# A change to a kernel

A Trainium2 kernel in raw Bass. Each change is traced through the code before it is run; then its result is given, and at the end why.

## The inputs

From the reference program:

~~~python
kernel_name = 'mk_adj_preln_d1_adj_r2_568cc6'
_drawn_inputs = setup_inputs
def setup_inputs(seed: int=0):
    np.random.seed(seed)
    _w = jnp.asarray
    def _rec_inputs():
        import jax
        import jax.numpy as jnp
        _gk = jax.random.key(seed)
        x = 7.22e-05 + 1 * jax.random.normal(jax.random.fold_in(_gk, 1), (4096, 256), jnp.float32)
        _a = jax.random.bernoulli(jax.random.fold_in(_gk, 2), 0.000488281, (4096, 4096))
        _a = jnp.logical_or(_a, jnp.eye(4096, dtype=bool))
        _af = _a.astype(jnp.float32)
        _af = _af * jax.random.uniform(jax.random.fold_in(_gk, 3), (4096, 4096), jnp.float32, 0.05, 1)
        adj = _af
        return (x, adj)
    x, adj = _rec_inputs()
    def _L0_gnn_setup():
        import jax, jax.numpy as jnp
        import numpy as np
        N = 8192
        F_IN = 256
        F_OUT = 256
        key = jax.random.key(seed)
        k = jax.random.split(key, 6)
        h = jax.random.normal(k[0], (N, F_IN), dtype=jnp.float32)
        adj = jax.random.uniform(k[1], (N, N), dtype=jnp.float32)
        W_neigh = jax.random.normal(k[2], (F_OUT, F_IN), dtype=jnp.float32) * (1.0 / np.sqrt(F_IN))
        b_neigh = jax.random.normal(k[3], (F_OUT,), dtype=jnp.float32) * 0.01
        W_self = jax.random.normal(k[4], (F_OUT, F_IN), dtype=jnp.float32) * (1.0 / np.sqrt(F_IN))
        b_self = jax.random.normal(k[5], (F_OUT,), dtype=jnp.float32) * 0.01
        return {'h': h, 'adj': adj, 'W_neigh': W_neigh, 'b_neigh': b_neigh, 'W_self': W_self, 'b_self': b_self}
    _L0_gnn_all = _L0_gnn_setup()
    _L0_gnn_in = {k: v for k, v in _L0_gnn_all.items() if k in ('W_neigh', 'b_neigh', 'W_self', 'b_self')}
    del _L0_gnn_all
    return {'x': x, 'adj': adj, 'L0_gnn_W_neigh': _L0_gnn_in['W_neigh'], 'L0_gnn_b_neigh': _L0_gnn_in['b_neigh'], 'L0_gnn_W_self': _L0_gnn_in['W_self'], 'L0_gnn_b_self': _L0_gnn_in['b_self']}
def setup_inputs(seed=0):
    import zlib
    import numpy as np
    out = dict(_drawn_inputs(seed))
    spreads = {}
    factors = {'L0_gnn_b_neigh': 8.0, 'L0_gnn_b_self': 8.0}
    for name, (base, spread) in spreads.items():
        noise = np.random.default_rng([zlib.crc32(name.encode()), seed]).standard_normal(out[name].shape)
        drawn = base * np.exp(spread * noise) if base else spread * noise
        out[name] = jnp.asarray(drawn.astype(out[name].dtype))
    for name, factor in factors.items():
        out[name] = (out[name] * factor).astype(out[name].dtype)
    return out
~~~

## The kernel

This version passes the check below.

~~~python
from contextlib import ExitStack
import concourse.bass as bass
from concourse import mybir
P = 128
ALU = mybir.AluOpType
ACT = mybir.ActivationFunctionType
AX = mybir.AxisListType
F32 = mybir.dt.float32
F32R = mybir.dt.float32r
LN_EPS = 1e-5
DEG_EPS = 1e-5
RING = 4
UJ = 2
UI = 4
def gnn_layer(nc, x, adj, wn, ws, bn, bs, out):
    _, T, F = x.shape
    Q, U, _, _, _ = adj.shape
    KC = F // P
    R = UI * P
    S = Q * U
    assert U * UJ == T and Q * UI == T and F == 2 * P and Q % 2 == 0 and Q == 8 and U == 16
    order = [(s % 2, s // 2) for s in range(2 * U)] + [(s // U, s % U) for s in range(2 * U, S)]
    last_unit = [max(s for s in range(S) if order[s][0] == q) for q in range(Q)]
    groups = [(0, 2), (2, 4)] + [(t, t + 4) for t in range(4, T, 4)]
    group_of_pair = [next(g for g, (a, b) in enumerate(groups) if a <= 2 * p < b) for p in range(T // 2)]
    turn_at = [32, 39, 46] + [16 * q + 8 for q in range(3, Q)]
    weigh_at = [36, 43, 52] + [16 * (q + 1) + 2 for q in range(3, Q)]
    with ExitStack() as ctx:
        def sb(name, shape, dt=F32):
            return ctx.enter_context(nc.sbuf_tensor(name, shape, dt))
        def sem(name):
            return ctx.enter_context(nc.semaphore(name))
        x_sb = sb("x_sb", [P, T, F])
        h_hi = sb("h_hi", [P, T, F], F32R)
        h_lo = sb("h_lo", [P, T, F], F32R)
        adj_raw = sb("adj_raw", [P, RING, UJ, R])
        adj_hi = sb("adj_hi", [P, RING, UJ, R], F32R)
        adj_lo = sb("adj_lo", [P, RING, UJ, R], F32R)
        h_row = sb("h_row", [P, 2, 2, F])
        w_raw = sb("w_raw", [P, KC, 2, F])
        w_hi = sb("w_hi", [P, KC, 2, F], F32R)
        w_lo = sb("w_lo", [P, KC, 2, F], F32R)
        p_hi = sb("p_hi", [P, KC, R], F32R)
        p_lo = sb("p_lo", [P, KC, R], F32R)
        ht_hi = sb("ht_hi", [P, KC, R], F32R)
        ht_lo = sb("ht_lo", [P, KC, R], F32R)
        own = sb("own", [P, UI, F])
        total = sb("total", [P, 2, UJ, R])
        sums = sb("sums", [P, R])
        ones = sb("ones", [P, 1])
        ident = sb("ident", [P, P])
        b_raw = sb("b_raw", [P, 2, F])
        b_sum = sb("b_sum", [P, 1, F])
        stats = sb("stats", [P, T, 6])
        mv = sb("mv", [P, T, 2])
        rstd = sb("rstd", [P, T])
        shift = sb("shift", [P, T])
        consts = sb("consts", [P, 3, 4])
        deg = sb("deg", [P, 2, UI])
        banks = ctx.enter_context(nc.psum_tensor("banks", [P, 8, 512], F32))
        x_parts = [(0, 2), (2, 4), (4, 8), (8, 16), (16, 24), (24, T)]
        s_x = [sem(f"x_loaded{n}") for n in range(len(x_parts))]
        s_w = sem("w_loaded")
        s_b = sem("b_loaded")
        s_raw = [sem(f"adj_raw_loaded{r}") for r in range(RING)]
        s_zero = sem("ident_zeroed")
        s_ident = sem("ident_ready")
        s_ones = sem("ones_ready")
        s_consts = sem("consts_ready")
        s_whi = sem("w_hi_ready")
        s_wlo = sem("w_lo_ready")
        s_bsum = sem("b_sum_ready")
        s_stats = sem("stats_done")
        s_mv = sem("mv_done")
        s_rstd = sem("rstd_step_done")
        s_shift = sem("shift_step_done")
        s_norm = sem("norm_ready")
        s_h = sem("h_pair_ready")
        s_hhi = sem("h_hi_ready")
        s_hlo = sem("h_lo_ready")
        s_hi = sem("adj_hi_ready")
        s_lo = sem("adj_lo_ready")
        s_add = sem("unit_added")
        s_used = sem("adj_unit_used")
        s_half = sem("first_feature_half_complete")
        s_phi = sem("p_hi_ready")
        s_plo = sem("p_lo_ready")
        s_again = sem("h_again_ready")
        s_turned = sem("h_turned")
        s_hthi = sem("ht_hi_ready")
        s_htlo = sem("ht_lo_ready")
        s_own = sem("own_product_done")
        s_owned = sem("own_product_taken")
        s_ownb = sem("own_with_bias")
        s_sums = sem("degree_sums_joined")
        s_summed = sem("degrees_summed")
        s_deg = sem("degree_step_done")
        s_rdeg = sem("rdeg_ready")
        s_weighed = sem("weighed")
        s_joined = sem("rows_joined")
        s_relu = sem("relu_ready")
        s_final = sem("rows_final")
        s_last = sem("last_block_step")
        s_out = sem("out_stored")
        MAIN = [[0, 1], [2, 3]]
        SMALL = [4, 5]
        TURNED = [6, 7]
        SUMMED = 7
        TAIL = [4, 5, 0, 1]
        block = ctx.enter_context(nc.Block())
        @block.sync
        def _(sp):
            def load_x(n):
                a, b = x_parts[n]
                sp.dma_start(x_sb[:, a:b, :], x[:, a:b, :]).then_inc(s_x[n], 16)
            def load_unit(s):
                q, u = order[s]
                if s >= RING:
                    old = s - RING
                    sp.wait_ge(s_hi, old + 1)
                    sp.wait_ge(s_lo, old + 1)
                    sp.wait_ge(s_add, old + 1)
                sp.dma_start(adj_raw[:, s % RING, :, :], adj[q, u, :, :, :]).then_inc(s_raw[s % RING], 16)
            def store_rows(q):
                rows = slice(q * UI, (q + 1) * UI)
                sp.wait_ge(s_final, q + 1)
                sp.dma_start(out[:, rows, :], x_sb[:, rows, :]).then_inc(s_out, 16)
            load_x(0)
            load_unit(0)
            load_unit(1)
            load_x(1)
            load_unit(2)
            load_x(2)
            load_unit(3)
            load_x(3)
            load_unit(4)
            load_unit(5)
            load_x(4)
            load_unit(6)
            load_unit(7)
            load_x(5)
            load_unit(8)
            sp.dma_start(w_raw[:, :, 0, :], wn).then_inc(s_w, 16)
            sp.dma_start(w_raw[:, :, 1, :], ws).then_inc(s_w, 16)
            sp.dma_start(b_raw[:, 0, :], bn.broadcast_to([P, F])).then_inc(s_b, 16)
            sp.dma_start(b_raw[:, 1, :], bs.broadcast_to([P, F])).then_inc(s_b, 16)
            for s in range(9, S):
                load_unit(s)
                for q in range(Q - 1):
                    if s == weigh_at[q] + 12:
                        store_rows(q)
            for b in range(UI):
                row = slice((Q - 1) * UI + b, (Q - 1) * UI + b + 1)
                sp.wait_ge(s_last, 2 * b + 2)
                sp.dma_start(out[:, row, :], x_sb[:, row, :]).then_inc(s_out, 16)
            sp.wait_ge(s_out, 16 * (Q - 1 + UI))
        @block.gpsimd
        def _(pool):
            def norm(g):
                a, b = groups[g]
                cols, n = slice(a, b), b - a
                mean, var = mv[:, cols, 0], mv[:, cols, 1]
                pool.wait_ge(s_mv, g + 1)
                nc.gpsimd.tensor_tensor(rstd[:, cols], var, consts[:, 0, 0:n], ALU.add).then_inc(s_rstd, 1)
                nc.gpsimd.tensor_tensor(shift[:, cols], mean, consts[:, 2, 0:n], ALU.mult).then_inc(s_shift, 1)
                pool.wait_ge(s_rstd, 2 * g + 1)
                nc.gpsimd.tensor_tensor(rstd[:, cols], rstd[:, cols], consts[:, 1, 0:n], ALU.pow).then_inc(s_rstd, 1)
                pool.wait_ge(s_rstd, 2 * g + 2)
                pool.wait_ge(s_shift, g + 1)
                nc.gpsimd.tensor_tensor(shift[:, cols], shift[:, cols], rstd[:, cols], ALU.mult).then_inc(s_norm, 1)
            def add_bias(q):
                pool.wait_ge(s_owned, q + 1)
                if q == 0:
                    pool.wait_ge(s_bsum, 1)
                nc.gpsimd.tensor_tensor(own[:, :, :], own[:, :, :], b_sum[:, :, :].broadcast_to([P, UI, F]), ALU.add) \
                  .then_inc(s_ownb, 1)
            def add_x(q):
                rows = slice(q * UI, (q + 1) * UI)
                pool.wait_ge(s_relu, q + 1)
                nc.gpsimd.tensor_tensor(x_sb[:, rows, :], x_sb[:, rows, :], own[:, :, :], ALU.add).then_inc(s_final, 1)
            nc.gpsimd.memset(ident[:, :], 0.0).then_inc(s_zero, 1)
            for n, value in enumerate((LN_EPS, -0.5, -1.0)):
                nc.gpsimd.memset(consts[:, n, :], value).then_inc(s_consts, 1)
            pool.wait_ge(s_consts, 3)
            norm(0)
            pool.wait_ge(s_zero, 1)
            nc.gpsimd.affine_select(out=ident[:, :], in_=ident[:, :], compare_op=ALU.not_equal, fill=1.0,
                                    base=0, pattern=[[-1, P]], channel_multiplier=1).then_inc(s_ident, 1)
            nc.gpsimd.memset(ones[:, :], 1.0).then_inc(s_ones, 1)
            norm(1)
            for s in range(S):
                if s >= 2 and s <= 26 and (s - 2) % 4 == 0:
                    norm((s - 2) // 4 + 2)
                for q in range(Q):
                    if s == turn_at[q] + 7:
                        add_bias(q)
                    if s == weigh_at[q] + 7:
                        add_x(q)
        @block.scalar
        def _(act):
            def split_unit(s):
                r = s % RING
                act.wait_ge(s_raw[r], 16 * (s // RING + 1))
                if s >= RING:
                    act.wait_ge(s_used, s - RING + 1)
                nc.scalar.activation(adj_hi[:, r, :, :], adj_raw[:, r, :, :], ACT.Copy).then_inc(s_hi, 1)
            def normalise(t, slot):
                return nc.scalar.activation(slot, x_sb[:, t, :], ACT.Relu, bias=shift[:, t:t + 1], scale=rstd[:, t:t + 1])
            def make_h(p):
                act.wait_ge(s_norm, group_of_pair[p] + 1)
                if p >= 2:
                    act.wait_ge(s_hlo, p - 1)
                normalise(2 * p, h_row[:, p % 2, 0, :])
                normalise(2 * p + 1, h_row[:, p % 2, 1, :]).then_inc(s_h, 1)
            def split_h(p):
                act.wait_ge(s_h, p + 1)
                nc.scalar.activation(h_hi[:, 2 * p:2 * p + 2, :], h_row[:, p % 2, :, :], ACT.Copy).then_inc(s_hhi, 1)
            def make_h_again(q):
                if q == 0:
                    act.wait_ge(s_hlo, T // 2)
                else:
                    act.wait_ge(s_turned, 2 * q)
                for t in range(UI):
                    last = normalise(q * UI + t, h_row[:, t // 2, t % 2, :])
                last.then_inc(s_again, 1)
            def turned_high(q):
                if q >= 1:
                    act.wait_ge(s_own, 2 * q)
                for k in range(KC):
                    act.wait_ge(s_turned, 2 * q + k + 1)
                    nc.scalar.activation(ht_hi[:, k, :], banks[:, TURNED[k], :], ACT.Copy).then_inc(s_hthi, 1)
            def take_own(q):
                act.wait_ge(s_own, 2 * q + 2)
                if q >= 1:
                    act.wait_ge(s_final, q)
                nc.scalar.activation(own[:, 0:2, :], banks[:, SMALL[0], :].rearrange("p (t f) -> p t f", t=2), ACT.Copy)
                nc.scalar.activation(own[:, 2:4, :], banks[:, SMALL[1], :].rearrange("p (t f) -> p t f", t=2), ACT.Copy) \
                  .then_inc(s_owned, 1)
            def product_high(q):
                if q >= 1:
                    act.wait_ge(s_weighed, 2 * q)
                for k in range(KC):
                    if k == 0:
                        act.wait_ge(s_half, q + 1)
                    else:
                        act.wait_ge(s_used, last_unit[q] + 1)
                    nc.scalar.activation(p_hi[:, k, :], banks[:, MAIN[q % 2][k], :], ACT.Copy).then_inc(s_phi, 1)
            def relu(q):
                act.wait_ge(s_joined, q + 1)
                nc.scalar.activation(own[:, :, :], own[:, :, :], ACT.Relu).then_inc(s_relu, 1)
            make_h(0)
            split_h(0)
            for s in range(S):
                split_unit(s)
                if s % 2 == 0 and s // 2 + 1 < T // 2:
                    make_h(s // 2 + 1)
                if s % 2 == 1 and s // 2 + 1 < T // 2:
                    split_h(s // 2 + 1)
                if s == 20:
                    act.wait_ge(s_w, 32)
                    nc.scalar.activation(w_hi[:, :, :, :], w_raw[:, :, :, :], ACT.Copy).then_inc(s_whi, 1)
                for q in range(Q):
                    if s == turn_at[q] + 1:
                        make_h_again(q)
                    if s == turn_at[q] + 4:
                        turned_high(q)
                    if s == turn_at[q] + 6:
                        take_own(q)
                    if q != 1 and s == last_unit[q] + 3 or q == 1 and s == weigh_at[0] + 4:
                        product_high(q)
                    if s == weigh_at[q] + 6:
                        relu(q)
            product_high(Q - 1)
        @block.vector
        def _(dve):
            def statistics(g):
                a, b = groups[g]
                for t in range(a, b):
                    last = nc.vector.bn_stats(stats[:, t, :], x_sb[:, t, :])
                last.then_inc(s_stats, 1)
            def means(g):
                a, b = groups[g]
                dve.wait_ge(s_stats, g + 1)
                for t in range(a, b):
                    last = nc.vector.bn_aggr(mv[:, t, :], stats[:, t, :])
                last.then_inc(s_mv, 1)
            def split_h(p):
                dve.wait_ge(s_hhi, p + 1)
                nc.vector.tensor_tensor(h_lo[:, 2 * p:2 * p + 2, :], h_row[:, p % 2, :, :],
                                        h_hi[:, 2 * p:2 * p + 2, :].bitcast(F32), ALU.subtract).then_inc(s_hlo, 1)
            def split_unit(s):
                r = s % RING
                dve.wait_ge(s_hi, s + 1)
                if s >= RING:
                    dve.wait_ge(s_used, s - RING + 1)
                nc.vector.tensor_tensor(adj_lo[:, r, :, :], adj_raw[:, r, :, :], adj_hi[:, r, :, :].bitcast(F32),
                                        ALU.subtract).then_inc(s_lo, 1)
            def add_unit(s):
                q, u = order[s]
                if u == 0:
                    if q >= 2:
                        dve.wait_ge(s_sums, q - 1)
                    nc.vector.tensor_copy(total[:, q % 2, :, :], adj_raw[:, s % RING, :, :]).then_inc(s_add, 1)
                else:
                    dve.wait_ge(s_add, s)
                    nc.vector.tensor_tensor(total[:, q % 2, :, :], total[:, q % 2, :, :], adj_raw[:, s % RING, :, :],
                                            ALU.add).then_inc(s_add, 1)
            def join_sums(q):
                dve.wait_ge(s_add, last_unit[q] + 1)
                if q >= 1:
                    dve.wait_ge(s_summed, q)
                nc.vector.tensor_tensor(sums[:, :], total[:, q % 2, 0, :], total[:, q % 2, 1, :], ALU.add).then_inc(s_sums, 1)
            def turned_low(q):
                for k in range(KC):
                    dve.wait_ge(s_hthi, 2 * q + k + 1)
                    nc.vector.tensor_tensor(ht_lo[:, k, :], banks[:, TURNED[k], :], ht_hi[:, k, :].bitcast(F32),
                                            ALU.subtract).then_inc(s_htlo, 1)
            def product_low(q):
                for k in range(KC):
                    dve.wait_ge(s_phi, 2 * q + k + 1)
                    nc.vector.tensor_tensor(p_lo[:, k, :], banks[:, MAIN[q % 2][k], :], p_hi[:, k, :].bitcast(F32),
                                            ALU.subtract).then_inc(s_plo, 1)
            def degrees(q):
                dve.wait_ge(s_summed, q + 1)
                nc.vector.tensor_scalar(deg[:, 0, :], banks[:, SUMMED, 0:UI], DEG_EPS, None, ALU.add).then_inc(s_deg, 1)
                dve.wait_ge(s_deg, q + 1)
                nc.vector.reciprocal(deg[:, 1, :], deg[:, 0, :]).then_inc(s_rdeg, 1)
            def join_rows(q):
                dve.wait_ge(s_weighed, 2 * q + 2)
                dve.wait_ge(s_ownb, q + 1)
                dve.wait_ge(s_rdeg, q + 1)
                for t in range(UI):
                    last = nc.vector.scalar_tensor_tensor(
                        out=own[:, t, :], in0=banks[:, SMALL[t // 2], (t % 2) * F:(t % 2 + 1) * F],
                        scalar=deg[:, 1, t:t + 1], in1=own[:, t, :], op0=ALU.mult, op1=ALU.add)
                last.then_inc(s_joined, 1)
            dve.wait_ge(s_x[0], 16)
            statistics(0)
            means(0)
            split_h(0)
            split_unit(0)
            add_unit(0)
            dve.wait_ge(s_x[1], 16)
            statistics(1)
            means(1)
            split_unit(1)
            add_unit(1)
            dve.wait_ge(s_x[2], 16)
            statistics(2)
            means(2)
            for s in range(2, S):
                if s % 2 == 0 and s < T:
                    split_h(s // 2)
                split_unit(s)
                add_unit(s)
                if s % 4 == 1 and (s - 1) // 4 + 2 < len(groups):
                    g = (s - 1) // 4 + 2
                    dve.wait_ge(s_x[g // 2 + 1], 16)
                    statistics(g)
                    means(g)
                if s == 21:
                    dve.wait_ge(s_whi, 1)
                    nc.vector.tensor_tensor(w_lo[:, :, :, :], w_raw[:, :, :, :], w_hi[:, :, :, :].bitcast(F32),
                                            ALU.subtract).then_inc(s_wlo, 1)
                    dve.wait_ge(s_b, 32)
                    nc.vector.tensor_tensor(b_sum[:, 0, :], b_raw[:, 0, :], b_raw[:, 1, :], ALU.add).then_inc(s_bsum, 1)
                for q in range(Q):
                    if s == turn_at[q] + 4:
                        turned_low(q)
                    if q != 1 and s == last_unit[q] + 3 or q == 1 and s == weigh_at[0] + 4:
                        product_low(q)
                    if q != 1 and s == last_unit[q] or q == 1 and s == weigh_at[0] + 4:
                        join_sums(q)
                    if s == weigh_at[q] + 3:
                        degrees(q)
                    if s == weigh_at[q] + 5:
                        join_rows(q)
            product_low(Q - 1)
            degrees(Q - 1)
            dve.wait_ge(s_ownb, Q)
            dve.wait_ge(s_rdeg, Q)
            for t in range(UI):
                row = (Q - 1) * UI + t
                dve.wait_ge(s_weighed, 2 * (Q - 1) + t + 1)
                nc.vector.scalar_tensor_tensor(out=own[:, t, :], in0=banks[:, TAIL[t], 0:F], scalar=deg[:, 1, t:t + 1],
                                               in1=own[:, t, :], op0=ALU.mult, op1=ALU.add).then_inc(s_last, 1)
                dve.wait_ge(s_last, 2 * t + 1)
                nc.vector.scalar_tensor_tensor(out=x_sb[:, row, :], in0=own[:, t, :], scalar=0.0, in1=x_sb[:, row, :],
                                               op0=ALU.max, op1=ALU.add).then_inc(s_last, 1)
        @block.tensor
        def _(pe):
            def add_unit(s):
                q, u = order[s]
                r = s % RING
                if s < T and s % 2 == 0:
                    pe.wait_ge(s_hlo, s // 2 + 1)
                if u == 0 and q >= 2:
                    pe.wait_ge(s_plo, 2 * (q - 1))
                pe.wait_ge(s_lo, s + 1)
                for k in range(KC):
                    bank = banks[:, MAIN[q % 2][k], :]
                    feats = slice(k * P, (k + 1) * P)
                    for a in range(UJ):
                        j = UJ * u + a
                        first, last = j == 0, j == T - 1
                        nc.tensor.matmul(bank, h_hi[:, j, feats], adj_hi[:, r, a, :], start=first, stop=False)
                        nc.tensor.matmul(bank, h_lo[:, j, feats], adj_hi[:, r, a, :], start=False, stop=False)
                        done = nc.tensor.matmul(bank, h_hi[:, j, feats], adj_lo[:, r, a, :], start=False, stop=last)
                    if k == 0 and u == U - 1:
                        done.then_inc(s_half, 1)
                done.then_inc(s_used, 1)
            def turn(q):
                pe.wait_ge(s_again, q + 1)
                if q == 0:
                    pe.wait_ge(s_ident, 1)
                else:
                    pe.wait_ge(s_htlo, 2 * q)
                if q >= 1:
                    pe.wait_ge(s_deg, q)
                for k in range(KC):
                    for t in range(UI):
                        last = nc.tensor.transpose(banks[:, TURNED[k], t * P:(t + 1) * P],
                                                   h_row[:, t // 2, t % 2, k * P:(k + 1) * P], ident[:, :])
                    last.then_inc(s_turned, 1)
            def small_product(bank, high, low, which, t):
                cols = slice(t * P, (t + 1) * P)
                terms = [(m, w, k) for k in range(KC) for m, w in ((high, w_hi), (high, w_lo), (low, w_hi))]
                for n, (m, w, k) in enumerate(terms):
                    last = nc.tensor.matmul(bank, m[:, k, cols], w[:, k, which, :], start=(n == 0),
                                            stop=(n == len(terms) - 1))
                return last
            def own_product(q):
                pe.wait_ge(s_htlo, 2 * q + 2)
                if q == 0:
                    pe.wait_ge(s_wlo, 1)
                else:
                    pe.wait_ge(s_joined, q)
                for t in range(UI):
                    last = small_product(banks[:, SMALL[t // 2], (t % 2) * F:(t % 2 + 1) * F], ht_hi, ht_lo, 1, t)
                    if t % 2 == 1:
                        last.then_inc(s_own, 1)
            def sum_degrees(q):
                pe.wait_ge(s_sums, q + 1)
                pe.wait_ge(s_htlo, 2 * q + 2)
                if q == 0:
                    pe.wait_ge(s_ones, 1)
                else:
                    pe.wait_ge(s_deg, q)
                for t in range(UI):
                    last = nc.tensor.matmul(banks[:, SUMMED, t:t + 1], sums[:, t * P:(t + 1) * P], ones[:, :],
                                            start=True, stop=True)
                last.then_inc(s_summed, 1)
            def weigh(q):
                pe.wait_ge(s_plo, 2 * q + 2)
                pe.wait_ge(s_owned, q + 1)
                for t in range(UI):
                    if q == Q - 1:
                        bank = banks[:, TAIL[t], 0:F]
                    else:
                        bank = banks[:, SMALL[t // 2], (t % 2) * F:(t % 2 + 1) * F]
                    last = small_product(bank, p_hi, p_lo, 0, t)
                    if q == Q - 1 or t % 2 == 1:
                        last.then_inc(s_weighed, 1)
            for s in range(S):
                add_unit(s)
                for q in range(Q):
                    if s == turn_at[q]:
                        turn(q)
                    if s == turn_at[q] + 2:
                        own_product(q)
                    if s == weigh_at[q] - 1:
                        sum_degrees(q)
                    if s == weigh_at[q]:
                        weigh(q)
            sum_degrees(Q - 1)
            weigh(Q - 1)
def kernel(x, adj, L0_gnn_W_neigh, L0_gnn_b_neigh, L0_gnn_W_self, L0_gnn_b_self):
    import numpy as np
    import concourse.bacc as bacc
    from concourse.bass_utils import run_bass_kernel_spmd
    x, adj, wn, bn, ws, bs = (np.asarray(a) for a in (
        x, adj, L0_gnn_W_neigh, L0_gnn_b_neigh, L0_gnn_W_self, L0_gnn_b_self))
    N, F = x.shape
    T, Q, U = N // P, N // (UI * P), N // (UJ * P)
    def turned_weights(w):
        return w.T.reshape(F // P, P, F).transpose(1, 0, 2)
    arrays = {
        "x_in": x.reshape(T, P, F).transpose(1, 0, 2),
        "adj_in": adj.reshape(Q, UI * P, U, UJ, P).transpose(0, 2, 4, 3, 1),
        "w_neigh": turned_weights(wn),
        "w_self": turned_weights(ws),
        "b_neigh": bn.reshape(1, F),
        "b_self": bs.reshape(1, F),
    }
    arrays = {name: np.ascontiguousarray(a) for name, a in arrays.items()}
    nc = bacc.Bacc("TRN2", target_bir_lowering=False, num_devices=1)
    args = [nc.dram_tensor(name, a.shape, mybir.dt.from_np(a.dtype), kind="ExternalInput").ap()
            for name, a in arrays.items()]
    args.append(nc.dram_tensor("rows_out", (P, T, F), F32, kind="ExternalOutput").ap())
    gnn_layer(nc, *args)
    result = run_bass_kernel_spmd(nc, [arrays], core_ids=[0])
    rows = result.results[0]["rows_out"]
    return np.ascontiguousarray(rows.transpose(1, 0, 2)).reshape(N, F)
~~~

## The check

Each version is built for the chip and then run in the instruction-level simulator with its race detector on. The run must end, and the outputs must be finite and agree with the reference within bounds. A version can fail by a data race, a semaphore race, a deadlock, NaN or inf, wrong values, a read of memory that it has not written, or a refusal by the build. The simulator fills memory that was never written with NaN and refuses most reads of bytes that still belong to an earlier tile.

## Change 1, to the kernel above

~~~diff
--- before.py
+++ after.py
@@ -12,6 +12,7 @@
 RING = 4
 UJ = 2
 UI = 4
+WARM = 9
 def gnn_layer(nc, x, adj, wn, ws, bn, bs, out):
     _, T, F = x.shape
     Q, U, _, _, _ = adj.shape
@@ -21,8 +22,10 @@
     assert U * UJ == T and Q * UI == T and F == 2 * P and Q % 2 == 0 and Q == 8 and U == 16
     order = [(s % 2, s // 2) for s in range(2 * U)] + [(s // U, s % U) for s in range(2 * U, S)]
     last_unit = [max(s for s in range(S) if order[s][0] == q) for q in range(Q)]
-    groups = [(0, 2), (2, 4)] + [(t, t + 4) for t in range(4, T, 4)]
-    group_of_pair = [next(g for g, (a, b) in enumerate(groups) if a <= 2 * p < b) for p in range(T // 2)]
+    PAIRS = T // 2
+    by_dma = [(q, u) for u in range(U) for q in range(2) if u % 2 != q]
+    by_vector = [order[s] not in by_dma for s in range(S)]
+    vector_added = [sum(by_vector[:s + 1]) for s in range(S)]
     turn_at = [32, 39, 46] + [16 * q + 8 for q in range(3, Q)]
     weigh_at = [36, 43, 52] + [16 * (q + 1) + 2 for q in range(3, Q)]
     with ExitStack() as ctx:
@@ -45,7 +48,8 @@
         ht_hi = sb("ht_hi", [P, KC, R], F32R)
         ht_lo = sb("ht_lo", [P, KC, R], F32R)
         own = sb("own", [P, UI, F])
-        total = sb("total", [P, 2, UJ, R])
+        total = sb("total", [P, 3, UJ, R])
+        total_dma = sb("total_dma", [P, 2, UJ, R])
         sums = sb("sums", [P, R])
         ones = sb("ones", [P, 1])
         ident = sb("ident", [P, P])
@@ -55,14 +59,21 @@
         mv = sb("mv", [P, T, 2])
         rstd = sb("rstd", [P, T])
         shift = sb("shift", [P, T])
-        consts = sb("consts", [P, 3, 4])
+        consts = sb("consts", [P, 3, 2])
         deg = sb("deg", [P, 2, UI])
         banks = ctx.enter_context(nc.psum_tensor("banks", [P, 8, 512], F32))
-        x_parts = [(0, 2), (2, 4), (4, 8), (8, 16), (16, 24), (24, T)]
-        s_x = [sem(f"x_loaded{n}") for n in range(len(x_parts))]
+        s_x = [sem(f"x_pair_loaded{n}") for n in range(PAIRS)]
+        s_x1 = sem("x_second_tile_loaded")
         s_w = sem("w_loaded")
         s_b = sem("b_loaded")
         s_raw = [sem(f"adj_raw_loaded{r}") for r in range(RING)]
+        s_raw0 = sem("first_half_unit_loaded")
+        s_warm = sem("warm_zeroed")
+        s_y = sem("first_tiles_scaled")
+        s_hhi0 = sem("first_tiles_h_hi")
+        s_hlo0 = sem("first_tile_h_lo")
+        s_hi0 = sem("first_half_unit_hi")
+        s_lo0 = sem("first_half_unit_lo")
         s_zero = sem("ident_zeroed")
         s_ident = sem("ident_ready")
         s_ones = sem("ones_ready")
@@ -81,6 +92,7 @@
         s_hi = sem("adj_hi_ready")
         s_lo = sem("adj_lo_ready")
         s_add = sem("unit_added")
+        s_dadd = [sem(f"unit_added_by_dma{q}") for q in range(2)]
         s_used = sem("adj_unit_used")
         s_half = sem("first_feature_half_complete")
         s_phi = sem("p_hi_ready")
@@ -92,6 +104,7 @@
         s_own = sem("own_product_done")
         s_owned = sem("own_product_taken")
         s_ownb = sem("own_with_bias")
+        s_both = sem("both_totals_joined")
         s_sums = sem("degree_sums_joined")
         s_summed = sem("degrees_summed")
         s_deg = sem("degree_step_done")
@@ -110,64 +123,82 @@
         block = ctx.enter_context(nc.Block())
         @block.sync
         def _(sp):
-            def load_x(n):
-                a, b = x_parts[n]
-                sp.dma_start(x_sb[:, a:b, :], x[:, a:b, :]).then_inc(s_x[n], 16)
+            def load_x(p):
+                sp.dma_start(x_sb[:, 2 * p:2 * p + 2, :], x[:, 2 * p:2 * p + 2, :]).then_inc(s_x[p], 16)
             def load_unit(s):
                 q, u = order[s]
                 if s >= RING:
                     old = s - RING
                     sp.wait_ge(s_hi, old + 1)
                     sp.wait_ge(s_lo, old + 1)
-                    sp.wait_ge(s_add, old + 1)
+                    if by_vector[old]:
+                        sp.wait_ge(s_add, vector_added[old])
                 sp.dma_start(adj_raw[:, s % RING, :, :], adj[q, u, :, :, :]).then_inc(s_raw[s % RING], 16)
             def store_rows(q):
                 rows = slice(q * UI, (q + 1) * UI)
                 sp.wait_ge(s_final, q + 1)
                 sp.dma_start(out[:, rows, :], x_sb[:, rows, :]).then_inc(s_out, 16)
-            load_x(0)
-            load_unit(0)
+            sp.dma_start(x_sb[:, 0, :], x[:, 0, :]).then_inc(s_x[0], 16)
+            sp.dma_start(adj_raw[:, 0, 0, :], adj[0, 0, :, 0, :]).then_inc(s_raw0, 16)
+            sp.dma_start(x_sb[:, 1, :], x[:, 1, :]).then_inc(s_x1, 16)
+            sp.dma_start(adj_raw[:, 0, 1, :], adj[0, 0, :, 1, :]).then_inc(s_raw[0], 16)
+            load_x(1)
             load_unit(1)
-            load_x(1)
             load_unit(2)
             load_x(2)
             load_unit(3)
             load_x(3)
-            load_unit(4)
-            load_unit(5)
-            load_x(4)
-            load_unit(6)
-            load_unit(7)
-            load_x(5)
-            load_unit(8)
-            sp.dma_start(w_raw[:, :, 0, :], wn).then_inc(s_w, 16)
-            sp.dma_start(w_raw[:, :, 1, :], ws).then_inc(s_w, 16)
-            sp.dma_start(b_raw[:, 0, :], bn.broadcast_to([P, F])).then_inc(s_b, 16)
-            sp.dma_start(b_raw[:, 1, :], bs.broadcast_to([P, F])).then_inc(s_b, 16)
-            for s in range(9, S):
+            for s in range(RING, S):
                 load_unit(s)
+                if s % 2 == 0 and s // 2 + 2 < PAIRS:
+                    load_x(s // 2 + 2)
+                if s == 9:
+                    sp.dma_start(w_raw[:, :, 0, :], wn).then_inc(s_w, 16)
+                if s == 11:
+                    sp.dma_start(w_raw[:, :, 1, :], ws).then_inc(s_w, 16)
+                if s == 13:
+                    sp.dma_start(b_raw[:, 0, :], bn.broadcast_to([P, F])).then_inc(s_b, 16)
+                    sp.dma_start(b_raw[:, 1, :], bs.broadcast_to([P, F])).then_inc(s_b, 16)
                 for q in range(Q - 1):
                     if s == weigh_at[q] + 12:
                         store_rows(q)
             for b in range(UI):
                 row = slice((Q - 1) * UI + b, (Q - 1) * UI + b + 1)
-                sp.wait_ge(s_last, 2 * b + 2)
+                sp.wait_ge(s_last, UI + b + 1)
                 sp.dma_start(out[:, row, :], x_sb[:, row, :]).then_inc(s_out, 16)
             sp.wait_ge(s_out, 16 * (Q - 1 + UI))
         @block.gpsimd
         def _(pool):
-            def norm(g):
-                a, b = groups[g]
-                cols, n = slice(a, b), b - a
+            def norm(g, cols, need):
+                n = cols.stop - cols.start
                 mean, var = mv[:, cols, 0], mv[:, cols, 1]
-                pool.wait_ge(s_mv, g + 1)
+                pool.wait_ge(s_mv, need)
                 nc.gpsimd.tensor_tensor(rstd[:, cols], var, consts[:, 0, 0:n], ALU.add).then_inc(s_rstd, 1)
                 nc.gpsimd.tensor_tensor(shift[:, cols], mean, consts[:, 2, 0:n], ALU.mult).then_inc(s_shift, 1)
                 pool.wait_ge(s_rstd, 2 * g + 1)
                 nc.gpsimd.tensor_tensor(rstd[:, cols], rstd[:, cols], consts[:, 1, 0:n], ALU.pow).then_inc(s_rstd, 1)
                 pool.wait_ge(s_rstd, 2 * g + 2)
-                pool.wait_ge(s_shift, g + 1)
+                pool.wait_ge(s_shift, g)
                 nc.gpsimd.tensor_tensor(shift[:, cols], shift[:, cols], rstd[:, cols], ALU.mult).then_inc(s_norm, 1)
+            def first_norm(t):
+                cols = slice(t, t + 1)
+                pool.wait_ge(s_mv, t + 1)
+                nc.gpsimd.tensor_tensor(rstd[:, cols], mv[:, cols, 1], consts[:, 0, 0:1], ALU.add).then_inc(s_rstd, 1)
+                pool.wait_ge(s_rstd, 2 * t + 1)
+                nc.gpsimd.tensor_tensor(rstd[:, cols], rstd[:, cols], consts[:, 1, 0:1], ALU.pow).then_inc(s_rstd, 1)
+            def first_shift():
+                nc.gpsimd.tensor_tensor(shift[:, 0:2], mv[:, 0:2, 0], consts[:, 2, :], ALU.mult).then_inc(s_shift, 1)
+                pool.wait_ge(s_shift, 1)
+                pool.wait_ge(s_rstd, 4)
+                nc.gpsimd.tensor_tensor(shift[:, 0:2], shift[:, 0:2], rstd[:, 0:2], ALU.mult).then_inc(s_norm, 1)
+            def add_unit(n):
+                q, u = by_dma[n]
+                pool.wait_ge(s_used, 2 * n + 1)
+                if n >= 2:
+                    pool.wait_ge(s_dadd[q], 16 * (n // 2))
+                    pool.dma_start(total_dma[:, q, :, :], adj[q, u, :, :, :], accum_op=ALU.add).then_inc(s_dadd[q], 16)
+                else:
+                    pool.dma_start(total_dma[:, q, :, :], adj[q, u, :, :, :]).then_inc(s_dadd[q], 16)
             def add_bias(q):
                 pool.wait_ge(s_owned, q + 1)
                 if q == 0:
@@ -182,15 +213,20 @@
             for n, value in enumerate((LN_EPS, -0.5, -1.0)):
                 nc.gpsimd.memset(consts[:, n, :], value).then_inc(s_consts, 1)
             pool.wait_ge(s_consts, 3)
-            norm(0)
+            first_norm(0)
+            first_norm(1)
+            first_shift()
             pool.wait_ge(s_zero, 1)
             nc.gpsimd.affine_select(out=ident[:, :], in_=ident[:, :], compare_op=ALU.not_equal, fill=1.0,
                                     base=0, pattern=[[-1, P]], channel_multiplier=1).then_inc(s_ident, 1)
             nc.gpsimd.memset(ones[:, :], 1.0).then_inc(s_ones, 1)
-            norm(1)
+            norm(2, slice(2, 4), 3)
             for s in range(S):
-                if s >= 2 and s <= 26 and (s - 2) % 4 == 0:
-                    norm((s - 2) // 4 + 2)
+                if s % 2 == 0 and s // 2 + 2 < PAIRS:
+                    p = s // 2 + 2
+                    norm(p + 1, slice(2 * p, 2 * p + 2), p + 2)
+                if s % 2 == 1 and s // 2 < len(by_dma):
+                    add_unit(s // 2)
                 for q in range(Q):
                     if s == turn_at[q] + 7:
                         add_bias(q)
@@ -207,13 +243,19 @@
             def normalise(t, slot):
                 return nc.scalar.activation(slot, x_sb[:, t, :], ACT.Relu, bias=shift[:, t:t + 1], scale=rstd[:, t:t + 1])
             def make_h(p):
-                act.wait_ge(s_norm, group_of_pair[p] + 1)
+                act.wait_ge(s_norm, p + 1)
                 if p >= 2:
                     act.wait_ge(s_hlo, p - 1)
                 normalise(2 * p, h_row[:, p % 2, 0, :])
                 normalise(2 * p + 1, h_row[:, p % 2, 1, :]).then_inc(s_h, 1)
+            def first_split(a):
+                act.wait_ge(s_y, a + 1)
+                nc.scalar.activation(h_hi[:, a, :], h_row[:, 0, a, :], ACT.Relu).then_inc(s_hhi0, 1)
+            def first_half_unit(a):
+                act.wait_ge(*((s_raw0, 16) if a == 0 else (s_raw[0], 16)))
+                nc.scalar.activation(adj_hi[:, 0, a, :], adj_raw[:, 0, a, :], ACT.Copy).then_inc(s_hi0 if a == 0 else s_hi, 1)
             def split_h(p):
-                act.wait_ge(s_h, p + 1)
+                act.wait_ge(s_h, p)
                 nc.scalar.activation(h_hi[:, 2 * p:2 * p + 2, :], h_row[:, p % 2, :, :], ACT.Copy).then_inc(s_hhi, 1)
             def make_h_again(q):
                 if q == 0:
@@ -248,9 +290,12 @@
             def relu(q):
                 act.wait_ge(s_joined, q + 1)
                 nc.scalar.activation(own[:, :, :], own[:, :, :], ACT.Relu).then_inc(s_relu, 1)
-            make_h(0)
-            split_h(0)
-            for s in range(S):
+            first_half_unit(0)
+            first_split(0)
+            first_split(1)
+            first_half_unit(1)
+            make_h(1)
+            for s in range(1, S):
                 split_unit(s)
                 if s % 2 == 0 and s // 2 + 1 < T // 2:
                     make_h(s // 2 + 1)
@@ -273,19 +318,32 @@
             product_high(Q - 1)
         @block.vector
         def _(dve):
-            def statistics(g):
-                a, b = groups[g]
-                for t in range(a, b):
+            def statistics(tiles, need):
+                for t in tiles:
                     last = nc.vector.bn_stats(stats[:, t, :], x_sb[:, t, :])
                 last.then_inc(s_stats, 1)
-            def means(g):
-                a, b = groups[g]
-                dve.wait_ge(s_stats, g + 1)
-                for t in range(a, b):
+                dve.wait_ge(s_stats, need)
+                for t in tiles:
                     last = nc.vector.bn_aggr(mv[:, t, :], stats[:, t, :])
                 last.then_inc(s_mv, 1)
+            def pair_statistics(p):
+                dve.wait_ge(s_x[p], 16)
+                statistics((2 * p, 2 * p + 1), p + 2)
+            def first_scaled(t):
+                dve.wait_ge(s_rstd, 2 * t + 2)
+                nc.vector.tensor_scalar(h_row[:, 0, t, :], x_sb[:, t, :], mv[:, t, 0:1], rstd[:, t:t + 1],
+                                        ALU.subtract, ALU.mult).then_inc(s_y, 1)
+            def first_low(t):
+                dve.wait_ge(s_hhi0, t + 1)
+                nc.vector.scalar_tensor_tensor(out=h_lo[:, t, :], in0=h_row[:, 0, t, :], scalar=0.0,
+                                               in1=h_hi[:, t, :].bitcast(F32), op0=ALU.max, op1=ALU.subtract) \
+                  .then_inc(s_hlo0 if t == 0 else s_hlo, 1)
+            def first_half_unit(a):
+                dve.wait_ge(*((s_hi0, 1) if a == 0 else (s_hi, 1)))
+                nc.vector.tensor_tensor(adj_lo[:, 0, a, :], adj_raw[:, 0, a, :], adj_hi[:, 0, a, :].bitcast(F32),
+                                        ALU.subtract).then_inc(s_lo0 if a == 0 else s_lo, 1)
             def split_h(p):
-                dve.wait_ge(s_hhi, p + 1)
+                dve.wait_ge(s_hhi, p)
                 nc.vector.tensor_tensor(h_lo[:, 2 * p:2 * p + 2, :], h_row[:, p % 2, :, :],
                                         h_hi[:, 2 * p:2 * p + 2, :].bitcast(F32), ALU.subtract).then_inc(s_hlo, 1)
             def split_unit(s):
@@ -297,19 +355,24 @@
                                         ALU.subtract).then_inc(s_lo, 1)
             def add_unit(s):
                 q, u = order[s]
-                if u == 0:
-                    if q >= 2:
-                        dve.wait_ge(s_sums, q - 1)
-                    nc.vector.tensor_copy(total[:, q % 2, :, :], adj_raw[:, s % RING, :, :]).then_inc(s_add, 1)
+                if u == (0 if q != 1 else 1):
+                    if q >= 3:
+                        dve.wait_ge(s_sums, q - 2)
+                    nc.vector.tensor_copy(total[:, q % 3, :, :], adj_raw[:, s % RING, :, :]).then_inc(s_add, 1)
                 else:
-                    dve.wait_ge(s_add, s)
-                    nc.vector.tensor_tensor(total[:, q % 2, :, :], total[:, q % 2, :, :], adj_raw[:, s % RING, :, :],
+                    dve.wait_ge(s_add, vector_added[s] - 1)
+                    nc.vector.tensor_tensor(total[:, q % 3, :, :], total[:, q % 3, :, :], adj_raw[:, s % RING, :, :],
                                             ALU.add).then_inc(s_add, 1)
             def join_sums(q):
-                dve.wait_ge(s_add, last_unit[q] + 1)
+                dve.wait_ge(s_add, vector_added[last_unit[q]])
+                if q < 2:
+                    dve.wait_ge(s_dadd[q], 16 * (len(by_dma) // 2))
+                    nc.vector.tensor_tensor(total[:, q % 3, :, :], total[:, q % 3, :, :], total_dma[:, q, :, :], ALU.add) \
+                      .then_inc(s_both, 1)
+                    dve.wait_ge(s_both, q + 1)
                 if q >= 1:
                     dve.wait_ge(s_summed, q)
-                nc.vector.tensor_tensor(sums[:, :], total[:, q % 2, 0, :], total[:, q % 2, 1, :], ALU.add).then_inc(s_sums, 1)
+                nc.vector.tensor_tensor(sums[:, :], total[:, q % 3, 0, :], total[:, q % 3, 1, :], ALU.add).then_inc(s_sums, 1)
             def turned_low(q):
                 for k in range(KC):
                     dve.wait_ge(s_hthi, 2 * q + k + 1)
@@ -334,30 +397,29 @@
                         out=own[:, t, :], in0=banks[:, SMALL[t // 2], (t % 2) * F:(t % 2 + 1) * F],
                         scalar=deg[:, 1, t:t + 1], in1=own[:, t, :], op0=ALU.mult, op1=ALU.add)
                 last.then_inc(s_joined, 1)
+            nc.vector.memset(p_hi[:, 0, :].bitcast(F32), 0.0).then_inc(s_warm, 1)
             dve.wait_ge(s_x[0], 16)
-            statistics(0)
-            means(0)
-            split_h(0)
-            split_unit(0)
+            statistics((0,), 1)
+            dve.wait_ge(s_x1, 16)
+            statistics((1,), 2)
+            first_scaled(0)
+            first_scaled(1)
+            first_low(0)
+            first_half_unit(0)
+            first_low(1)
+            first_half_unit(1)
+            pair_statistics(1)
             add_unit(0)
-            dve.wait_ge(s_x[1], 16)
-            statistics(1)
-            means(1)
             split_unit(1)
-            add_unit(1)
-            dve.wait_ge(s_x[2], 16)
-            statistics(2)
-            means(2)
+            pair_statistics(2)
             for s in range(2, S):
                 if s % 2 == 0 and s < T:
                     split_h(s // 2)
                 split_unit(s)
-                add_unit(s)
-                if s % 4 == 1 and (s - 1) // 4 + 2 < len(groups):
-                    g = (s - 1) // 4 + 2
-                    dve.wait_ge(s_x[g // 2 + 1], 16)
-                    statistics(g)
-                    means(g)
+                if s % 2 == 0 and s // 2 + 2 < PAIRS:
+                    pair_statistics(s // 2 + 2)
+                if by_vector[s]:
+                    add_unit(s)
                 if s == 21:
                     dve.wait_ge(s_whi, 1)
                     nc.vector.tensor_tensor(w_lo[:, :, :, :], w_raw[:, :, :, :], w_hi[:, :, :, :].bitcast(F32),
@@ -369,26 +431,41 @@
                         turned_low(q)
                     if q != 1 and s == last_unit[q] + 3 or q == 1 and s == weigh_at[0] + 4:
                         product_low(q)
-                    if q != 1 and s == last_unit[q] or q == 1 and s == weigh_at[0] + 4:
+                    if q >= 2 and s == last_unit[q] or q < 2 and s == weigh_at[q] - 2:
                         join_sums(q)
                     if s == weigh_at[q] + 3:
                         degrees(q)
                     if s == weigh_at[q] + 5:
                         join_rows(q)
+            degrees(Q - 1)
             product_low(Q - 1)
-            degrees(Q - 1)
             dve.wait_ge(s_ownb, Q)
             dve.wait_ge(s_rdeg, Q)
             for t in range(UI):
-                row = (Q - 1) * UI + t
                 dve.wait_ge(s_weighed, 2 * (Q - 1) + t + 1)
                 nc.vector.scalar_tensor_tensor(out=own[:, t, :], in0=banks[:, TAIL[t], 0:F], scalar=deg[:, 1, t:t + 1],
                                                in1=own[:, t, :], op0=ALU.mult, op1=ALU.add).then_inc(s_last, 1)
-                dve.wait_ge(s_last, 2 * t + 1)
+            for t in range(UI):
+                row = (Q - 1) * UI + t
+                dve.wait_ge(s_last, t + 1)
                 nc.vector.scalar_tensor_tensor(out=x_sb[:, row, :], in0=own[:, t, :], scalar=0.0, in1=x_sb[:, row, :],
                                                op0=ALU.max, op1=ALU.add).then_inc(s_last, 1)
         @block.tensor
         def _(pe):
+            def first_unit():
+                for a in range(UJ):
+                    for stage, (m, high) in enumerate(((h_hi, adj_hi), (h_lo, adj_hi), (h_hi, adj_lo))):
+                        if stage == 0:
+                            pe.wait_ge(*((s_hi0, 1) if a == 0 else (s_hi, 1)))
+                            pe.wait_ge(s_hhi0, a + 1)
+                        elif stage == 1:
+                            pe.wait_ge(*((s_hlo0, 1) if a == 0 else (s_hlo, 1)))
+                        else:
+                            pe.wait_ge(*((s_lo0, 1) if a == 0 else (s_lo, 1)))
+                        for k in range(KC):
+                            done = nc.tensor.matmul(banks[:, MAIN[0][k], :], m[:, a, k * P:(k + 1) * P], high[:, 0, a, :],
+                                                    start=(a == 0 and stage == 0), stop=False)
+                done.then_inc(s_used, 1)
             def add_unit(s):
                 q, u = order[s]
                 r = s % RING
@@ -454,14 +531,27 @@
                 pe.wait_ge(s_plo, 2 * q + 2)
                 pe.wait_ge(s_owned, q + 1)
                 for t in range(UI):
-                    if q == Q - 1:
-                        bank = banks[:, TAIL[t], 0:F]
-                    else:
-                        bank = banks[:, SMALL[t // 2], (t % 2) * F:(t % 2 + 1) * F]
-                    last = small_product(bank, p_hi, p_lo, 0, t)
-                    if q == Q - 1 or t % 2 == 1:
+                    last = small_product(banks[:, SMALL[t // 2], (t % 2) * F:(t % 2 + 1) * F], p_hi, p_lo, 0, t)
+                    if t % 2 == 1:
                         last.then_inc(s_weighed, 1)
-            for s in range(S):
+            def weigh_last():
+                pe.wait_ge(s_owned, Q)
+                for k in range(KC):
+                    pe.wait_ge(s_plo, 2 * (Q - 1) + k + 1)
+                    for t in range(UI):
+                        cols = slice(t * P, (t + 1) * P)
+                        for n, (m, w) in enumerate(((p_hi, w_hi), (p_hi, w_lo), (p_lo, w_hi))):
+                            last = nc.tensor.matmul(banks[:, TAIL[t], 0:F], m[:, k, cols], w[:, k, 0, :],
+                                                    start=(k == 0 and n == 0), stop=(k == KC - 1 and n == 2))
+                        if k == KC - 1:
+                            last.then_inc(s_weighed, 1)
+            pe.wait_ge(s_warm, 1)
+            for _ in range(WARM):
+                nc.tensor.matmul(banks[:, SMALL[0], :], p_hi[:, 0, 0:P], p_hi[:, 0, :], start=True, stop=True)
+            first_unit()
+            for s in range(1, S):
+                if s == S - 1:
+                    sum_degrees(Q - 1)
                 add_unit(s)
                 for q in range(Q):
                     if s == turn_at[q]:
@@ -472,8 +562,7 @@
                         sum_degrees(q)
                     if s == weigh_at[q]:
                         weigh(q)
-            sum_degrees(Q - 1)
-            weigh(Q - 1)
+            weigh_last()
 def kernel(x, adj, L0_gnn_W_neigh, L0_gnn_b_neigh, L0_gnn_W_self, L0_gnn_b_self):
     import numpy as np
     import concourse.bacc as bacc
~~~

### Trace

1. The diff, hunk by hunk.
 - WARM = 9 appears. `groups` gives way to PAIRS, `by_dma`, `by_vector` and `vector_added`.
 - `total` grows to 3 slots, `total_dma` is new and `consts` shrinks to [P,3,2].
 - New semaphores: per-pair `s_x`, then `s_x1`, `s_raw0`, `s_warm`, `s_y`, `s_hhi0`, `s_hlo0`, `s_hi0`, `s_lo0`, `s_dadd`, `s_both`.
 - SP: unit 0 and x pair 0 load in halves, x loads by pair, the s_add wait becomes conditional, and the tail waits `UI + b + 1`.
 - Pool: `first_norm`, `first_shift`, norm per pair, and accumulating DMAs into `total_dma`.
 - ACT: `first_split`, `first_half_unit`, shifted counts in `split_h`.
 - DVE: merged statistics, scaled first tiles, moved `join_sums`, p_hi memset, reordered tail.
 - PE: warm matmuls into bank 4, `first_unit`, `weigh_last`, earlier `sum_degrees(Q - 1)`.

2. Space, bytes per partition. x_sb, h_hi, h_lo: 98304. Three adj rings: 49152, giving 147456. h_row 4096, w 12288, p and ht 16384, own 4096: 184320. total 12288, total_dma 8192, sums 2048: 206848. ones 4, ident 512, b_raw 2048, b_sum 1024: 210436. stats 768, mv 256, rstd 128, shift 128, consts 24, deg 32: 211772. The Trainium skill's SBUF page gives 224 less 16 KiB, about 208 KiB, which is 212992. About 1.2 KiB is left, and rounding the two odd-sized tensors up to 32 bytes costs 36. It fits, narrowly.

3. The DMA units. `u % 2 != q` gives n=0 (1,0), n=1 (0,1), n=2 (1,2), up to n=15 (0,15): eight per q. The first two are plain copies that write all of `total_dma[:, q]`, so no accumulate meets unwritten bytes. n=2 waits `s_dadd[1]` at 16, n=3 waits `s_dadd[0]` at 16, n=14 and n=15 wait 112. Could two accumulates on one slot overlap? The DMA page says an accumulate reads and later writes with nothing holding the bytes, and that the full increment means landed. Each waits for every predecessor of its q, so only one is in flight per semaphore. The join waits 128 = 16*8. It is issued from gpsimd, where accumulation is allowed.

4. Ring reuse. Is adj_raw of a DMA unit overwritten early now that its s_add wait is gone? Its only readers are ACT (`s_hi`) and the DVE subtraction (`s_lo`), both still awaited. For vector units, s=0,3,4,7 give vector_added 1,2,3,4; load 4 waits 1 and load 7 waits 2. Unit 0's halves bring s_hi and s_lo to 1 only on half 1, which follows half 0 on its engine. `s_raw[0]` gets 16 from half 1, then 32 from unit 4, issued after s_hi reached 1. No count is shared wrongly.

5. Totals. q=0 begins at u=0 (s=0); q=1 begins at u=1 (s=3), a vector unit, so the copy initialises slot 1. q=3 reuses slot 0 after `s_sums >= 1`; join 0 happens at s=34, before s=48. Accumulation waits `vector_added[s] - 1`, the immediately preceding DVE add. `s_both` reaches q+1 before the halves are added. Joins run at 34, 41, 47, 63, so the s_sums counts hold.

6. Statistics and norm counts. Tiles 0 and 1 give s_stats and s_mv 1 and 2; pair p gives p+2. `first_norm` brings s_rstd to 2 and then 4; norm(2) reaches 5 and 6, matching `2*g+1` and `2*g+2`. s_shift is 1 after `first_shift` and 2 in norm(2), matching `wait_ge(s_shift, g)`. s_norm is p+1 for pair p, except that pair 0 needs no ACT wait. The last pair, 15, is loaded after unit 26, measured on DVE at s=26 and normed on Pool at s=26: g=16, need 17, consistent.

7. Pair 0. `first_scaled` reads mv, written by DVE itself. Is that same-engine read ordered? `s_rstd >= 2t+2` comes from Pool after its `s_mv >= t+1`, so yes. ACT waits s_y; `first_low` waits s_hhi0 and computes max(y,0) minus the rounded relu, the proper low part. h_row slot 0 is rewritten by make_h(2) under `s_hlo >= 1`, posted by first_low(1), after first_low(0) on the FIFO. s_h and s_hhi lose one count each, and both split_h waits drop to p; s_hlo stays at p+1.

8. Does the start-up close a cycle? ACT: half 0, splits 0 and 1, half 1, make_h(1). The last waits s_norm 2, hence DVE `pair_statistics(1)`, behind the DVE half 1, which waits s_hi 1, already posted by ACT. Pool norm(2) waits s_mv 3 from that same DVE step. Then Pool add_unit(0) waits s_used 1, which `first_unit` supplies with no need of Pool's later work. Middle trip: Pool s=11 waits s_used 11, so unit 10 and pair 5; norm of pair 5 was issued at Pool s=6. Pool's last such wait, s=31, needs unit 30. No cycle is found.

9. `first_unit`: each bank gets start only at a=0, stage 0. Waits: s_hi0 and s_hhi0 1 for half 0; s_hi 1 and s_hhi0 2 for half 1; s_hlo0/s_hlo and s_lo0/s_lo likewise. One s_used increment. Correct.

10. Warm matmuls. p_hi[:,0,:] is written as 512 fp32 zeros by DVE and PE waits s_warm, so nothing unwritten is read. Bank 4 has no other user until own_product(0), on the same queue, whose first matmul has start=True. ACT's first p_hi write waits s_half, a later PE increment. The memset writes through an fp32 view of an F32R tensor; the Trainium skill does not say whether a builder objects to that, and zero is exact in either form.

11. Moved joins. PE sum_degrees(0) at 35 needs DVE s=34, which needs s_used 31 at most: available. sum_degrees(1) at 42 needs join 1 at DVE 41, which waits s_summed 1, done at PE 35. `sum_degrees(Q - 1)` now precedes add_unit(127): it needs DVE's split and add of unit 127, which need s_used 124, and turned_low(7) at 124. ACT at 126 needs s_own from PE 122. PE has finished units to 126, so it proceeds. Bank 7's earlier readers are covered by s_htlo and s_deg, and the open group lies in banks 2 and 3.

12. Tail. `weigh_last` with k=0 waits s_plo 15, then 16; its four sums lie in separate banks 4, 5, 0, 1, with one start each. Banks 0 and 1 were evacuated before weigh(6); banks 4 and 5 are guarded by s_owned 8. Meanwhile ACT and DVE read bank 2 or 3 and DVE bank 7: no shared bank. s_weighed runs 15 to 18. s_last reaches 4 from the own writes, then 5 to 8; SP's `UI + b + 1` matches. degrees before product_low needs only s_summed 8, posted before unit 127.

13. No fault was found. The riskiest new access is the accumulating DMA into total_dma, closed by `pool.wait_ge(s_dadd[q], 16 * (n // 2))` and the join's wait for 128. What remains is the narrow space margin and the fp32 view of p_hi. The forecast is a pass.

Verdict before the run: it passes the check (chance of passing: 83 in 100).

### Result

The version passed the check. It also gave the right result on a Trainium2 chip.

## Why change 1 passed

A near version deadlocked:

~~~text
DeadlockException: Deadlock detected!
simulate(): machine quiescent with 6 timeline(s) still parked — deadlock:
  Core 0: DVE waits for an instruction of its own.
  Core 0: DVE is stuck at I-1715 (TensorCopy, kernel.py:361): degree_sums_joined (Sem162) is 0 and must be >= 1. DVE I-1734 (TensorTensor, kernel.py:375) would add 1, but comes 11 instructions after this wait, on the same engine; 7 more instructions would add to it.
[cut]
~~~

From that version to this one:

~~~diff
--- before.py
+++ after.py
@@ -49,5 +49,5 @@
         ht_lo = sb("ht_lo", [P, KC, R], F32R)
         own = sb("own", [P, UI, F])
-        total = sb("total", [P, 2, UJ, R])
+        total = sb("total", [P, 3, UJ, R])
         total_dma = sb("total_dma", [P, 2, UJ, R])
         sums = sb("sums", [P, R])
@@ -357,10 +357,10 @@
                 q, u = order[s]
                 if u == (0 if q != 1 else 1):
-                    if q >= 2:
-                        dve.wait_ge(s_sums, q - 1)
-                    nc.vector.tensor_copy(total[:, q % 2, :, :], adj_raw[:, s % RING, :, :]).then_inc(s_add, 1)
+                    if q >= 3:
+                        dve.wait_ge(s_sums, q - 2)
+                    nc.vector.tensor_copy(total[:, q % 3, :, :], adj_raw[:, s % RING, :, :]).then_inc(s_add, 1)
                 else:
                     dve.wait_ge(s_add, vector_added[s] - 1)
-                    nc.vector.tensor_tensor(total[:, q % 2, :, :], total[:, q % 2, :, :], adj_raw[:, s % RING, :, :],
+                    nc.vector.tensor_tensor(total[:, q % 3, :, :], total[:, q % 3, :, :], adj_raw[:, s % RING, :, :],
                                             ALU.add).then_inc(s_add, 1)
             def join_sums(q):
@@ -368,10 +368,10 @@
                 if q < 2:
                     dve.wait_ge(s_dadd[q], 16 * (len(by_dma) // 2))
-                    nc.vector.tensor_tensor(total[:, q, :, :], total[:, q, :, :], total_dma[:, q, :, :], ALU.add) \
+                    nc.vector.tensor_tensor(total[:, q % 3, :, :], total[:, q % 3, :, :], total_dma[:, q, :, :], ALU.add) \
                       .then_inc(s_both, 1)
                     dve.wait_ge(s_both, q + 1)
                 if q >= 1:
                     dve.wait_ge(s_summed, q)
-                nc.vector.tensor_tensor(sums[:, :], total[:, q % 2, 0, :], total[:, q % 2, 1, :], ALU.add).then_inc(s_sums, 1)
+                nc.vector.tensor_tensor(sums[:, :], total[:, q % 3, 0, :], total[:, q % 3, 1, :], ALU.add).then_inc(s_sums, 1)
             def turned_low(q):
                 for k in range(KC):
~~~

The tightest place is the reuse of `total`. The change moves the join of row block 0 from `s == last_unit[q]`, s=30, to `s == weigh_at[q] - 2`, s=34, so that the DMA-added half can arrive. Block 2 starts its total at s=32, before that join on the same DVE queue.

With two slots, block 2 shares slot 0 with block 0 and runs `dve.wait_ge(s_sums, q - 1)`, a wait for 1. The near version stopped exactly there: a TensorCopy on DVE wants `degree_sums_joined` at least 1, and the TensorTensor that adds 1 "comes 11 instructions after this wait, on the same engine". The wanted value 1 fits only q=2 in the code. The earlier kernel was protected because its join 0 stood at s=30.

`total[:, q % 3, :, :]` gives block 2 a slot of its own and no wait. Block 3 (s=48) waits for `s_sums` 1, posted at s=34; block 4 (s=64) for 2, posted at s=41; block 5 (s=80) for 3, posted at s=47. Every increment now precedes its wait in DVE order. The rule comes from the code and the message: an engine cannot pass a wait whose only increments stand later in its own stream.

The trace in hindsight. The forecast was right. Step 5 decided it: "q=3 reuses slot 0 after `s_sums >= 1`; join 0 happens at s=34, before s=48" is exactly the order that the near version lacks. Step 13 called the accumulating DMA the riskiest access; its closing lines hold, but the place shown by the near run is the one in step 5. Recounted: 211772 bytes and 36 of rounding, DMA waits 16, 112 and 128, `vector_added` 1 to 4, `s_plo` 15 and 16, `s_weighed` 15 to 18, `s_last` 5 to 8. The pass settles the doubts left open: the space fits, and the builder accepts the memset through the fp32 view of `p_hi`, where step 10 had no rule to rest on. The chip run also gave the right result.

To carry over. When a change moves the instruction that frees a buffer slot later in an engine's stream, list each slot's next first write on that engine, and check that the increment it waits for still comes earlier in that same stream.
